# A change to a kernel

A Trainium2 kernel in raw Bass. Each change is traced through the code before it is run; then its result is given, and at the end why.

## The inputs

From the reference program:

~~~python
kernel_name = 'mk_hybrid_d1_jaxref_r8_0c0990'
~~~

The reference program's inputs, by name, type and shape:

~~~text
L0_attn_a_x: float32 [32, 256, 128]
L0_attn_a_Wq: float32 [128, 128]
L0_attn_a_bq: float32 [128]
L0_attn_a_Wk: float32 [128, 16]
L0_attn_a_bk: float32 [16]
L0_attn_a_Wv: float32 [128, 16]
L0_attn_a_bv: float32 [16]
L0_attn_a_Wo: float32 [128, 128]
L0_attn_a_bo: float32 [128]
L0_attn_b_Wqkv: float32 [384, 128]
L0_attn_b_Wproj: float32 [128, 128]
L0_attn_b_bproj: float32 [128]
L0_ffn_W_exp: float32 [128, 512]
L0_ffn_b_exp: float32 [512]
L0_ffn_up_weights: float32 [9, 256, 2, 2]
L0_ffn_up_bias: float32 [512]
L0_ffn_down_weights: float32 [9, 256, 2, 2]
L0_ffn_W_con: float32 [512, 128]
L0_ffn_b_con: float32 [128]
L0_ffn_down_bias: float32 [128]
~~~

## The kernel

This version passes the check below. Parts that the changes do not touch are left out, as marked.

~~~python
from contextlib import ExitStack
import numpy as np
import concourse.bass as bass
from concourse import mybir
F32 = mybir.dt.float32
BF16 = mybir.dt.bfloat16
ALU = mybir.AluOpType
ACT = mybir.ActivationFunctionType
AX_X = mybir.AxisListType.X
BATCH, SEQ, DIM = 32, 256, 128
HEADS, KV, HD = 16, 2, 8
HPK = HEADS // KV
# ... lines 13 to 20 stand in the diff
TPB = SEQ // P
NG = BATCH * SEQ // TOK
HID = 512
CH = HID // P
STAGES = HID.bit_length() - 1
KVW = DIM + HEADS
# ... lines 27 to 30 left out
LAG = {"P": 0, "W": 1, "F": 2, "L": 3, "G": 4}
TURNS = NG + max(LAG.values())
FULL = range(max(LAG.values()) + 1, NG)
def active(turn, stage):
    return not isinstance(turn, int) or 0 <= turn - LAG[stage] < NG
def value(eng, v):
    return v if isinstance(v, int) else eng.to_reg(v)
class Count:
    def __init__(self, sem, events, unit=1):
        self.sem, self.events, self.unit = sem, events, unit
    def after(self, turn, event):
        at = self.events.index(event)
        groups = [turn - LAG[e[0]] + (1 if k <= at else 0) for k, e in enumerate(self.events)]
        if isinstance(turn, int):
            return self.unit * sum(min(max(g, 0), NG) for g in groups)
# ... lines 46 to 58 stand in the diff
    nc, x, wq, bq, wk, bk, wv, bv, wo, bo, wqkv_t, wproj_t, bproj, w_exp, b_exp, up_w, up_b,
    down_w, w_con_t, b_con, down_b, ident_c, kvmask_c, band_c, vones_c, out,
):
    with ExitStack() as ctx:
        def sb(name, shape, dt=F32):
            return ctx.enter_context(nc.sbuf_tensor(name, shape, dt))
        def sem(name):
            return ctx.enter_context(nc.semaphore(name))
        ident = sb("ident", [P, P])
        identb = sb("identb", [P, P], BF16)
        kvmask = sb("kvmask", [P, KVW])
# ... lines 70 to 72 left out
        wq_s = sb("wq_s", [P, P])
        wkv_s = sb("wkv_s", [P, 2 * KV * HD])
        wo_s = sb("wo_s", [P, P])
        wl_s = sb("wl_s", [P, 3 * P])
        wp_s = sb("wp_s", [P, P])
        bq_s = sb("bq_s", [P, 1])
        bkv_s = sb("bkv_s", [2 * KV * HD, 1])
        bo_s = sb("bo_s", [P, P])
# ... lines 81 to 101 left out
        xs = {s: sb(f"x_{s}", [P, TILES, P]) for s in "PWFLG"}
        xn = {s: sb(f"xn_{s}", [P, TILES, P]) for s in "PWFL"}
        xb = {s: sb(f"xb_{s}", [P, TILES, P]) for s in "PWFL"}
        stats = {s: sb(f"stats_{s}", [P, TILES, 6]) for s in "PWFL"}
        mv = {s: sb(f"mv_{s}", [P, TILES, 2]) for s in "PWFL"}
        rv = {s: sb(f"rv_{s}", [P, TILES]) for s in "PWFL"}
        nm = {s: sb(f"nm_{s}", [P, TILES]) for s in "PWFL"}
        rstd = {s: sb(f"rstd_{s}", [P, TILES]) for s in "PWFL"}
# ... lines 110 to 117 stand in the diff
        probs = sb("probs", [P, 2, HPK, KV, SPAN])
        probs_t = sb("probs_t", [P, 2, HPK, P])
        o_raw = sb("o_raw", [P, 2, HPK, 32])
        recip = sb("recip", [P, 2, KV, HPK])
        o_w = sb("o_w", [P, TILES, P])
        o_wt = sb("o_wt", [P, TOK])
        hid = {s: sb(f"hid_{s}", [P, CH, TOK]) for s in "FG"}
        neg_q = sb("neg_q", [P, TOK])
        phi_q = sb("phi_q", [P, TOK])
        neg_k = sb("neg_k", [P, 2, 2, P])
        phi_k = sb("phi_k", [P, TILES, P])
        v_ext = sb("v_ext", [P, TILES, KVW])
        kvs = sb("kvs", [P, GB, KVW])
        norm = sb("norm", [P, 2, 2, HEADS])
        rnorm = sb("rnorm", [P, 2, 2, HEADS])
        o_l = sb("o_l", [P, TILES, P])
        o_lt = sb("o_lt", [P, TOK])
        ps_s = ctx.enter_context(nc.psum_tensor("ps_s", [P, 2, 512], F32))
        ps_t = ctx.enter_context(nc.psum_tensor("ps_t", [P, HPK, P], F32))
        ring = [ctx.enter_context(nc.psum_tensor(f"ring{i}", [P, 512], F32)) for i in range(4)]
        def bank(name):
            return ring[int(BANK[name])]
        consts_in = sem("consts_in")
        weights_in = sem("weights_in")
        up_in = [sem(f"up_in{n}") for n in range(STAGES)]
        down_in = [sem(f"down_in{n}") for n in range(STAGES)]
        cleared = sem("cleared")
        half_set = sem("half_set")
        consts_made = sem("consts_made")
        up_step = sem("up_step")
# ... lines 148 to 150 left out
        b1_made = sem("b1_made")
        w2_made = sem("w2_made")
        bffn_made = sem("bffn_made")
# ... lines 154 to 171 stand in the diff
        def row(ap):
            return ap.rearrange("(a n) -> a n", a=1)
        def column(ap):
# ... lines 175 to 181 left out
        def products(eng, weights, s, src, to0, to1, step, rows=P):
# ... lines 183 to 193 left out
        def _(sp):
# ... lines 195 to 208 left out
            def turn(t):
                if active(t, "P"):
                    seen = value(sp, normed.after(t - 1, "P.xn"))
                    sp.wait_ge(consts_in, 16 * 4)
                    sp.wait_ge(normed.sem, seen)
                    seen = value(sp, biased.after(t - 1, "P.xb"))
                    sp.wait_ge(consts_in, 16 * 4)
                    sp.wait_ge(biased.sem, seen)
                    sp.dma_start(xs["P"][:], x_v[t]).then_inc(x_in.sem, 16)
                if isinstance(t, int) and t == 0:
                    for dst, src in weights:
# ... lines 220 to 234 stand in the diff
                    sp.wait_ge(product.sem, seen)
                    sp.wait_ge(consts_in, 16 * 4)
# ... lines 237 to 266 stand in the diff
                turn(t)
            for t in range(FULL[-1] + 1, TURNS):
                turn(t)
            sp.wait_ge(y_out.sem, 16 * NG)
        @block.gpsimd
        def _(pool):
            nc.gpsimd.memset(half[:], -0.5).then_inc(half_set, 1)
            nc.gpsimd.memset(kv_t[:], 0.0).then_inc(cleared, 1)
            nc.gpsimd.memset(v_ext[:], 1.0).then_inc(cleared, 1)
            nc.gpsimd.memset(kx[:], 0.0).then_inc(cleared, 1)
            def normalise(t, s, freed_t, freed):
                seen = value(pool, vec.after(t, f"{s}.mv"))
                pool.wait_ge(half_set, 1)
                pool.wait_ge(vec.sem, seen)
# ... lines 281 to 295 left out
                last.then_inc(normed.sem, 1)
            def add_bias(t, s, bias, freed):
                pool.wait_ge(drained[BANK[freed]].sem, drained[BANK[freed]].after(t, freed))
                nc.gpsimd.tensor_tensor(xb[s][:], xs[s][:], bias[:].rearrange("p (a n) -> p a n", a=1)
                                        .to_broadcast([P, TILES, P]), ALU.add).then_inc(biased.sem, 1)
            def butterfly_down():
                src, dst = w2t, w2tb
                for n, s in enumerate(reversed(range(STAGES))):
                    pool.wait_ge(down_in[n], 16)
                    pool.wait_ge(down_step, 3 * n)
                    products(nc.gpsimd, down_s[:, n % SLOTS], s, src, dprod0, dprod1, down_step)
                    pool.wait_ge(down_step, 3 * n + 2)
                    nc.gpsimd.tensor_tensor(paired(dst, s), split(dprod0, s), split(dprod1, s), ALU.add
                                            ).then_inc(down_step, 1)
                    src, dst = dst, src
            def turn(t):
                if active(t, "P"):
                    normalise(t, "P", t - 1, "P.xT")
# ... lines 314 to 325 stand in the diff
                    add_bias(t, "L", bffn_s, "G.down")
# ... lines 327 to 334 stand in the diff
                turn(t)
            for t in range(FULL[-1] + 1, TURNS):
                turn(t)
        @block.tensor
        def _(pe):
            def free(t, name):
                own = drained[BANK[name]]
                at = own.events.index(name)
                value = own.after(t, name) - own.unit
                pe.wait_ge(own.sem, value)
            def transposes(t, name, src):
                for j in range(TILES):
                    last = nc.tensor.transpose(bank(name)[:, P * j:P * (j + 1)], src[:, j], ident[:])
                last.then_inc(product.sem, 1)
            def norm_transposed(t, s, made_t, made):
                name = f"{s}.xT"
                pe.wait_ge(normed.sem, normed.after(made_t, made))
                free(t, name)
                transposes(t, name, xn[made[0]])
            def scores(t, j):
# ... lines 355 to 370 stand in the diff
                pe.wait_ge(v_in.sem, v_in.after(t - 1, "P.v"))
                free(t, "W.V")
                transposes(t, "W.V", vx_t)
            def probs_transposed(t, j):
                name = f"W.T{j}"
                pe.wait_ge(probs_ready.sem, probs_ready.after(t, f"W.{j}"))
                free(t, name)
                for h in range(HPK):
                    last = nc.tensor.transpose(ps_t[:, h], probs[:, j % 2, h].rearrange("p k u -> p (k u)"), ident[:])
                last.then_inc(product.sem, 1)
# ... lines 381 to 387 stand in the diff
                    last = nc.tensor.matmul(bank(name)[32 * c:32 * c + 32, 0:HPK * 32], vx[:, j, c],
                                            probs_t[:, j % 2, :, 32 * c:32 * c + 32], start=True, stop=True)
                last.then_inc(product.sem, 1)
# ... lines 391 to 403 stand in the diff
                        last = nc.tensor.matmul(bank(name)[:, P * j:P * (j + 1)], hid[s][:, c, P * j:P * (j + 1)],
                                                w2[:, c], start=(c == 0), stop=(c == CH - 1))
                last.then_inc(product.sem, 1)
            def project(t, name, src, weights):
                free(t, name)
                for j in range(TILES):
                    last = nc.tensor.matmul(bank(name)[:, P * j:P * (j + 1)], src[:, P * j:P * (j + 1)],
# ... lines 411 to 417 stand in the diff
            def linear_kv_rows(t, m):
                name = f"L.k{m}"
                free(t, name)
                for i in range(2):
                    j = 2 * m + i
# ... lines 423 to 430 stand in the diff
                    for i in range(TPB):
                        j = TPB * b + i
                        last = nc.tensor.matmul(bank("L.kv")[:, KVW * b:KVW * (b + 1)], phi_k[:, j], v_ext[:, j],
                                                start=(i == 0), stop=(i == TPB - 1))
                last.then_inc(product.sem, 1)
# ... lines 436 to 443 stand in the diff
                    last = nc.tensor.matmul(bank(name)[:, KVW * i:KVW * (i + 1)], phi_q[:, P * j:P * (j + 1)],
                                            kvs[:, j // TPB], start=True, stop=True)
                last.then_inc(product.sem, 1)
            def turn(t):
# ... lines 448 to 524 stand in the diff
            for t in range(FULL[0]):
                turn(t)
                if t == 0:
                    pe.wait_ge(down_step, 3 * STAGES)
                    for c in range(CH):
                        last = nc.tensor.transpose(ps_t[:, c], w2tb[:, P * c:P * (c + 1)], ident[:])
                    last.then_inc(prep_product, 1)
                    pe.wait_ge(bias_step, 3 * STAGES + 1)
                    for c in range(CH):
                        last = nc.tensor.matmul(ps_t[:, CH, c:c + 1], b1rowb[:, P * c:P * (c + 1)],
                                                ident[0:1, 0:1], start=True, stop=True)
                    last.then_inc(prep_product, 1)
# ... lines 537 to 543 left out
        def _(act):
            def copy_out(t, name, dst, freed_t, freed):
                act.wait_ge(product.sem, product.after(t, name))
                act.wait_ge(product.sem, product.after(freed_t, freed))
                nc.scalar.activation(dst, bank(name)[:], ACT.Copy).then_inc(drained[BANK[name]].sem, 1)
            def gelus(t, s):
                for c in range(CH):
                    name = f"{s}.up{c}"
                    act.wait_ge(product.sem, product.after(t, name))
                    if c == 0:
                        act.wait_ge(product.sem, product.after(t - 1, f"{s}.down"))
                    nc.scalar.activation(hid[s][:, c], bank(name)[:], ACT.Gelu, bias=b1[:, c:c + 1]
                                         ).then_inc(drained[BANK[name]].sem, 1)
            def exponentials(t, j):
                act.wait_ge(drained["S"].sem, drained["S"].after(t, f"W.S{j}"))
                p = probs[:, j % 2].rearrange("p h k u -> p (h k u)")
                nc.scalar.activation(p, p, ACT.Exp).then_inc(probs_ready.sem, 1)
            def probs_out(t, j):
                name = f"W.T{j}"
                act.wait_ge(product.sem, product.after(t, name))
                act.wait_ge(product.sem, product.after(t if j >= 2 else t - 1, f"W.PV{(j - 2) % 4}"))
                nc.scalar.activation(probs_t[:, j % 2], ps_t[:], ACT.Copy).then_inc(drained["T"].sem, 1)
            def phi_parts(t, name, src, neg, e):
# ... lines 567 to 630 stand in the diff
            with act.Fori(FULL[0], FULL[-1] + 1) as t:
                turn(t)
            for t in range(FULL[-1] + 1, TURNS):
                turn(t)
        @block.vector
        def _(dve):
            def moments(t, s):
                for j in range(TILES):
                    last = nc.vector.bn_stats(stats[s][:, j], xs[s][:, j])
                last.then_inc(vec.sem, 1)
                seen, read = value(dve, vec.after(t, f"{s}.bn")), value(dve, normed.after(t - 1, f"{s}.xn"))
                dve.wait_ge(consts_in, 16 * 4)
                dve.wait_ge(vec.sem, seen)
                dve.wait_ge(normed.sem, read)
                for j in range(TILES):
                    last = nc.vector.bn_aggr(mv[s][:, j], stats[s][:, j])
                last.then_inc(vec.sem, 1)
            def residual(t, s, name, base, base_t, base_s):
                dve.wait_ge(product.sem, product.after(t, name))
                dve.wait_ge(biased.sem, biased.after(base_t, f"{base_s}.xb"))
                own = drained[BANK[name]]
                nc.vector.tensor_tensor(xs[s][:].rearrange("p j n -> p (j n)"), bank(name)[:],
                                        xb[base][:].rearrange("p j n -> p (j n)"), ALU.add).then_inc(own.sem, 1)
                if s != "G":
                    dve.wait_ge(own.sem, own.after(t, name))
                    moments(t, s)
            def shift_by_max(t, j):
                dve.wait_ge(product.sem, product.after(t, f"W.S{j}"))
                s = ps_s[:].rearrange("p a (h u) -> p (a h) u", u=SPAN)
                nc.vector.tensor_reduce(rowmax[:, j], s, AX_X, ALU.max).then_inc(vec.sem, 1)
                dve.wait_ge(vec.sem, vec.after(t, f"W.max{j}"))
                dve.wait_ge(product.sem, product.after(t if j >= 2 else t - 1, f"W.T{(j - 2) % 4}"))
                m = rowmax[:, j].rearrange("p (k h a) -> p k h a", k=KV, a=1).to_broadcast([P, KV, HPK, SPAN])
                nc.vector.tensor_tensor(probs[:, j % 2].rearrange("p h k u -> p k h u"),
                                        ps_s[:].rearrange("p k (h u) -> p k h u", u=SPAN), m, ALU.subtract
                                        ).then_inc(drained["S"].sem, 1)
            def head_outputs(t, j):
                name = f"W.PV{j}"
                own = drained[BANK[name]]
# ... lines 670 to 683 left out
            def phi(t, name, src, out_):
                dve.wait_ge(phi_exp.sem, phi_exp.after(t, name))
                nc.vector.scalar_tensor_tensor(out_, src, 0.0, out_, ALU.max, ALU.add
                                               ).then_inc(drained[BANK[name]].sem, 1)
            def linear_normalised(t, m):
# ... lines 689 to 698 left out
                nc.vector.tensor_tensor(
# ... lines 700 to 702 left out
                    ALU.mult).then_inc(drained[BANK[name]].sem, 1)
            def butterfly_up():
                src, dst = w1, w1b
                rsrc, rdst = b1row, b1rowb
                for s in range(STAGES):
                    dve.wait_ge(up_in[s], 16)
                    dve.wait_ge(up_step, 3 * s)
# ... lines 710 to 712 left out
                    dve.wait_ge(up_step, 3 * s + 2)
                    nc.vector.tensor_tensor(paired(dst, s), split(prod0, s), split(prod1, s), ALU.add
                                            ).then_inc(up_step, 1)
                    dve.wait_ge(bias_step, 3 * s + 2)
                    nc.vector.tensor_tensor(paired(rdst, s, 1), split(row0, s, 1), split(row1, s, 1), ALU.add
                                            ).then_inc(bias_step, 1)
                    src, dst = dst, src
                    rsrc, rdst = rdst, rsrc
# ... lines 721 to 775 stand in the diff
                                  .to_broadcast([P, HPK, SPAN])).then_inc(consts_made, 1)
            for t in range(FULL[0]):
                turn(t)
                if t == 0:
# ... lines 780 to 782 left out
                    nc.vector.tensor_copy(w2[:], ps_t[:, 0:CH]).then_inc(w2_made, 1)
                    nc.vector.tensor_copy(b1[:], ps_t[:, CH, 0:CH]).then_inc(b1_made, 1)
# ... lines 785 to 789 left out
N_CLEARED = 3
# ... lines 791 to 795 left out
    kvmask = np.concatenate([same, of_head], axis=1)
# ... lines 797 to 800 left out
        for kv in range(KV):
# ... lines 802 to 805 left out
_F = "L0_ffn_"
# ... lines 807 to 810 left out
    ident, kvmask, band, vones = constants()
    up = np.ascontiguousarray(a[_F + "up_weights"].transpose(0, 2, 3, 1)).reshape(STAGES, 2 * HID)
    down = np.ascontiguousarray(a[_F + "down_weights"].transpose(0, 3, 2, 1)).reshape(STAGES, 2 * HID)
# ... lines 814 to 829 left out
~~~

## The check

Each version is built for the chip and then run in the instruction-level simulator with its race detector on. The run must end, and the outputs must be finite and agree with the reference within bounds. A version can fail by a data race, a semaphore race, a deadlock, NaN or inf, wrong values, a read of memory that it has not written, or a refusal by the build. The simulator fills memory that was never written with NaN and refuses most reads of bytes that still belong to an earlier tile. The race detector takes semaphore waits and drains, with what follows from them, as order. Queue order serves between TensorE's matmuls and transposes, except in the row-tile case below; on another engine it does not order a compute instruction's write after an earlier compute instruction's read, whatever the distance. It also counts as data races, when nothing orders them, two engines on one PSUM bank and 32-partition quadrant, reads included; two matmuls from different row tiles of one tiling mode into one bank and quadrant; and two Pool instructions in which different Q7 cores both read or both write the same 16 partitions, the cores being counted from each operand's start partition. A wait on an engine's compute instruction covers its earlier compute instructions. Most reads of SBUF or PSUM bytes last written under another tensor's name are refused, padding included.

## Change 1, to the kernel above

~~~diff
--- before.py
+++ after.py
@@ -13,8 +13,8 @@
 WIN = 32
 SPAN = 2 * WIN
 PAD = WIN // 2
-PSEQ = SEQ + 2 * PAD
 P = 128
+TSPAN = P + 2 * PAD
 TILES = 4
 TOK = TILES * P
 GB = TOK // SEQ
@@ -46,13 +46,13 @@
         lag = sum(LAG[e[0]] - (1 if k <= at else 0) for k, e in enumerate(self.events))
         return turn * (self.unit * len(self.events)) - self.unit * lag
 PRODUCTS = [
-    ("W.S0", "S"), ("W.V", "0"), ("F.xT", "1"), ("F.up0", "2"), ("F.up1", "3"), ("F.up2", "0"),
-    ("F.up3", "1"), ("W.T0", "T"), ("W.S1", "S"), ("L.xT", "2"), ("W.PV0", "3"), ("F.down", "0"),
-    ("L.q", "1"), ("W.T1", "T"), ("W.S2", "S"), ("L.k0", "2"), ("L.k1", "3"), ("W.PV1", "0"),
-    ("G.xT", "1"), ("G.up0", "2"), ("G.up1", "3"), ("G.up2", "0"), ("G.up3", "1"), ("W.T2", "T"),
-    ("W.S3", "S"), ("L.kv", "2"), ("W.PV2", "3"), ("G.down", "0"), ("P.xT", "1"), ("L.out0", "2"),
-    ("L.out1", "3"), ("W.T3", "T"), ("P.q", "0"), ("P.kv", "1"), ("W.PV3", "2"), ("L.oT", "3"),
-    ("W.oT", "0"), ("L.proj", "1"), ("W.proj", "2"),
+    ("W.S0", "S"), ("L.xT", "0"), ("L.q", "1"), ("L.k0", "2"), ("L.k1", "3"), ("W.S1", "S"),
+    ("W.T0", "T"), ("L.kv", "0"), ("W.V", "1"), ("W.S2", "S"), ("W.T1", "T"), ("W.PV0", "2"),
+    ("L.out0", "3"), ("L.out1", "0"), ("W.S3", "S"), ("W.PV1", "1"), ("W.T2", "T"), ("F.xT", "2"),
+    ("F.up0", "3"), ("F.up1", "0"), ("F.up2", "1"), ("F.up3", "2"), ("P.xT", "3"), ("P.kv", "0"),
+    ("P.q", "1"), ("W.T3", "T"), ("W.PV2", "2"), ("G.xT", "3"), ("G.up0", "0"), ("G.up1", "1"),
+    ("G.up2", "2"), ("G.up3", "3"), ("W.PV3", "0"), ("F.down", "1"), ("W.oT", "2"), ("L.oT", "3"),
+    ("W.proj", "0"), ("L.proj", "1"), ("G.down", "2"),
 ]
 BANK = dict(PRODUCTS)
 def window_and_linear_attention_with_butterfly_ffn(
@@ -110,8 +110,8 @@
         nmr = {s: sb(f"nmr_{s}", [P, TILES]) for s in "PWFL"}
         x_t = {s: sb(f"xT_{s}", [P, TOK]) for s in "PFLG"}
         q_t = sb("q_t", [P, TOK])
-        kv_t = sb("kv_t", [2 * KV * HD, GB, PSEQ])
-        kx = sb("kx", [P, HEADS, GB, PSEQ])
+        kv_t = sb("kv_t", [2 * KV * HD, TILES, TSPAN])
+        kx = sb("kx", [P, HEADS, TILES * TSPAN])
         vx_t = sb("vx_t", [P, TILES, KV * SPAN])
         vx = sb("vx", [P, TILES, 4, 32])
         rowmax = sb("rowmax", [P, TILES, HEADS])
@@ -154,18 +154,18 @@
         product = Count(sem("product"), [n for n, _ in PRODUCTS])
         drained = {b: Count(sem(f"drained_{b}"), [n for n, k in PRODUCTS if k == b]) for b in "ST0123"}
         vec = Count(sem("vector_result"), [
-            "W.max0", "W.max1", "P.bn", "P.mv", "W.rs0", "W.o0", "F.bn", "F.mv", "W.max2", "W.rs1", "W.o1",
-            "W.max3", "W.rs2", "W.o2", "L.nrm0", "L.rn0", "L.nrm1", "L.rn1", "W.rs3", "W.o3",
-            "L.bn", "L.mv", "W.bn", "W.mv"])
+            "W.max0", "P.bn", "P.mv", "W.max1", "W.max2", "W.rs0", "W.o0", "L.nrm0", "L.rn0", "L.nrm1", "L.rn1",
+            "W.max3", "W.rs1", "W.o1", "W.rs2", "W.o2", "W.rs3", "W.o3", "F.bn", "F.mv",
+            "W.bn", "W.mv", "L.bn", "L.mv"])
         probs_ready = Count(sem("probs_ready"), ["W.0", "W.1", "W.2", "W.3"])
         negated = Count(sem("negated"), ["L.q", "L.k0", "L.k1"])
         phi_exp = Count(sem("phi_exp"), ["L.q", "L.k0", "L.k1"])
         pool_step = Count(sem("pool_step"), [f"{s}.{e}" for s in "PFLW" for e in ("rv", "rstd", "nm", "nmr")])
         normed = Count(sem("normed"), [f"{s}.xn" for s in "PFLW"])
-        biased = Count(sem("biased"), ["F.xb", "L.xb", "W.xb", "P.xb"])
+        biased = Count(sem("biased"), ["P.xb", "F.xb", "L.xb", "W.xb"])
         x_in = Count(sem("x_in"), ["P.x"], 16)
         kx_in = Count(sem("kx_in"), ["P.kx"], 16 * HEADS)
-        v_in = Count(sem("v_in"), ["P.v"], 16 * 4 * KV * GB)
+        v_in = Count(sem("v_in"), ["P.v"], 16 * 4 * KV)
         y_out = Count(sem("y_out"), ["G.y"], 16)
         x_v = x.rearrange("b (j p) d -> (b j) p d", p=P).rearrange("(g j) p d -> g p j d", j=TILES)
         y_v = out.rearrange("b (j p) d -> (b j) p d", p=P).rearrange("(g j) p d -> g p j d", j=TILES)
@@ -220,15 +220,10 @@
                         sp.dma_start(dst, src).then_inc(weights_in, 16)
                     for n in range(SLOTS):
                         butterfly_weights(n)
-                if active(t, "G"):
-                    seen = value(sp, drained["0"].after(t, "G.down"))
+                if active(t, "P"):
+                    seen = value(sp, drained[BANK["P.kv"]].after(t, "P.kv"))
                     sp.wait_ge(consts_in, 16 * 4)
-                    sp.wait_ge(drained["0"].sem, seen)
-                    sp.dma_start(y_v[t - LAG["G"]], xs["G"][:]).then_inc(y_out.sem, 16)
-                if active(t, "P"):
-                    seen = value(sp, drained["1"].after(t, "P.kv"))
-                    sp.wait_ge(consts_in, 16 * 4)
-                    sp.wait_ge(drained["1"].sem, seen)
+                    sp.wait_ge(drained[BANK["P.kv"]].sem, seen)
                     sp.wait_ge(cleared, N_CLEARED)
                     seen = value(sp, product.after(t, "W.V"))
                     sp.wait_ge(consts_in, 16 * 4)
@@ -237,30 +232,30 @@
                     for c in range(4):
                         for kv in range(KV):
                             r = KV * HD + kv * HD
-                            for b in range(GB):
-                                sp.dma_start(vx_t[32 * c + kv * HD:32 * c + (kv + 1) * HD, TPB * b:TPB * (b + 1),
-                                                  kv * SPAN:(kv + 1) * SPAN],
-                                             windows(kv_t[r:r + HD, b, :], 32 * c)).then_inc(v_in.sem, 16)
+                            sp.dma_start(vx_t[32 * c + kv * HD:32 * c + (kv + 1) * HD, :, kv * SPAN:(kv + 1) * SPAN],
+                                         kv_t[r:r + HD, :, 32 * c:32 * c + SPAN]).then_inc(v_in.sem, 16)
                     seen = value(sp, product.after(t, "W.S3"))
                     sp.wait_ge(consts_in, 16 * 4)
                     sp.wait_ge(product.sem, seen)
                     for h in range(HEADS):
                         kv = h // HPK
-                        sp.dma_start(kx[h * HD:(h + 1) * HD, h, :, PAD:PAD + SEQ],
-                                     kv_t[kv * HD:(kv + 1) * HD, :, PAD:PAD + SEQ]).then_inc(kx_in.sem, 16)
+                        sp.dma_start(kx[h * HD:(h + 1) * HD, h],
+                                     kv_t[kv * HD:(kv + 1) * HD].rearrange("d j n -> d (j n)")).then_inc(kx_in.sem, 16)
                 if isinstance(t, int) and t == 0:
                     for n in range(SLOTS, STAGES):
                         sp.wait_ge(bias_step, 3 * (n - SLOTS) + 2)
                         sp.wait_ge(down_step, 3 * (n - SLOTS) + 2)
                         butterfly_weights(n)
+                if active(t, "G"):
+                    seen = value(sp, drained[BANK["G.down"]].after(t, "G.down"))
+                    sp.wait_ge(consts_in, 16 * 4)
+                    sp.wait_ge(drained[BANK["G.down"]].sem, seen)
+                    sp.dma_start(y_v[t - LAG["G"]], xs["G"][:]).then_inc(y_out.sem, 16)
             def butterfly_weights(n):
                 m = STAGES - 1 - n
                 sp.dma_start(up_s[:, n % SLOTS], up_w[n:n + 1].to_broadcast([P, 2 * HID])).then_inc(up_in[n], 16)
                 sp.dma_start(down_s[:, n % SLOTS], down_w[m:m + 1].to_broadcast([P, 2 * HID])
                              ).then_inc(down_in[n], 16)
-            def windows(src, off):
-                return bass.AP(src.tensor, src.offset + off,
-                               [list(src.ap[0]), [P, TPB], [1, SPAN]])
             for t in range(FULL[0]):
                 turn(t)
             with sp.Fori(FULL[0], FULL[-1] + 1) as t:
@@ -314,12 +309,14 @@
                 if isinstance(t, int) and t == 0:
                     pool.wait_ge(weights_in, 16 * N_WEIGHTS)
                     nc.gpsimd.tensor_tensor(bffn_s[:], bcon_s[:], bdown_s[:], ALU.add).then_inc(bffn_made, 1)
-                    nc.gpsimd.tensor_tensor(xb["P"][:], xs["P"][:], bo_s[:].rearrange("p (a n) -> p a n", a=1)
-                                            .to_broadcast([P, TILES, P]), ALU.add).then_inc(biased.sem, 1)
+                    add_bias(t, "P", bo_s, "W.proj")
                     butterfly_down()
                     pool.wait_ge(bffn_made, 1)
                 if active(t, "F"):
                     normalise(t, "F", t, "L.xT")
+                if active(t, "P") and not (isinstance(t, int) and t == 0):
+                    add_bias(t, "P", bo_s, "W.proj")
+                if active(t, "F"):
                     add_bias(t, "F", bproj_s, "L.proj")
                 if active(t, "L"):
                     normalise(t, "L", t, "G.xT")
@@ -327,8 +324,6 @@
                 if active(t, "W"):
                     normalise(t, "W", t, "F.xT")
                     add_bias(t, "W", bffn_s, "F.down")
-                if active(t, "P") and not (isinstance(t, int) and t == 0):
-                    add_bias(t, "P", bo_s, "W.proj")
             for t in range(FULL[0]):
                 turn(t)
             with pool.Fori(FULL[0], FULL[-1] + 1) as t:
@@ -355,16 +350,15 @@
                 name = f"W.S{j}"
                 if j == 0:
                     pe.wait_ge(kx_in.sem, kx_in.after(t - 1, "P.kx"))
-                    pe.wait_ge(drained["0"].sem, drained["0"].after(t - 1, "P.q"))
+                    pe.wait_ge(drained[BANK["P.q"]].sem, drained[BANK["P.q"]].after(t - 1, "P.q"))
                 free(t, name)
-                b, off = j // TPB, P * (j % TPB)
                 for a in range(2):
                     nc.tensor.matmul(ps_s[:, a], identb[:], bandb[:], start=True, stop=False,
                                      skip_group_check=True)
                     for c in range(4):
                         last = nc.tensor.matmul(
                             ps_s[32 * c:32 * c + 32, a], q_t[:, P * j + 32 * c:P * j + 32 * c + 32],
-                            kx[:, HPK * a:HPK * (a + 1), b, off + 32 * c:off + 32 * c + SPAN],
+                            kx[:, HPK * a:HPK * (a + 1), TSPAN * j + 32 * c:TSPAN * j + 32 * c + SPAN],
                             start=False, stop=True, skip_group_check=True)
                 last.then_inc(product.sem, 1)
             def values_transposed(t):
@@ -381,7 +375,7 @@
             def weighted_values(t, j):
                 name = f"W.PV{j}"
                 if j == 0:
-                    pe.wait_ge(drained["0"].sem, drained["0"].after(t, "W.V"))
+                    pe.wait_ge(drained[BANK["W.V"]].sem, drained[BANK["W.V"]].after(t, "W.V"))
                 pe.wait_ge(drained["T"].sem, drained["T"].after(t, f"W.T{j}"))
                 free(t, name)
                 for c in range(4):
@@ -391,13 +385,13 @@
             def ffn_up(t, s, c):
                 name = f"{s}.up{c}"
                 if c == 0:
-                    pe.wait_ge(drained["1"].sem, drained["1"].after(t, f"{s}.xT"))
+                    pe.wait_ge(drained[BANK[f"{s}.xT"]].sem, drained[BANK[f"{s}.xT"]].after(t, f"{s}.xT"))
                 free(t, name)
                 nc.tensor.matmul(bank(name)[:], w1b[:, P * c:P * (c + 1)], x_t[s][:], start=True, stop=True
                                  ).then_inc(product.sem, 1)
             def ffn_down(t, s):
                 name = f"{s}.down"
-                pe.wait_ge(drained["1"].sem, drained["1"].after(t, f"{s}.up{CH - 1}"))
+                pe.wait_ge(drained[BANK[f"{s}.up{CH - 1}"]].sem, drained[BANK[f"{s}.up{CH - 1}"]].after(t, f"{s}.up{CH - 1}"))
                 free(t, name)
                 for j in range(TILES):
                     for c in range(CH):
@@ -411,7 +405,7 @@
                                             weights[:], start=True, stop=True)
                 last.then_inc(product.sem, 1)
             def linear_q(t):
-                pe.wait_ge(drained["2"].sem, drained["2"].after(t, "L.xT"))
+                pe.wait_ge(drained[BANK["L.xT"]].sem, drained[BANK["L.xT"]].after(t, "L.xT"))
                 free(t, "L.q")
                 nc.tensor.matmul(bank("L.q")[:], wl_s[:, 0:P], x_t["L"][:], start=True, stop=True
                                  ).then_inc(product.sem, 1)
@@ -423,8 +417,16 @@
                     last = nc.tensor.matmul(bank(name)[:, 2 * P * i:2 * P * (i + 1)], x_t["L"][:, P * j:P * (j + 1)],
                                             wl_s[:, P:3 * P], start=True, stop=True)
                 last.then_inc(product.sem, 1)
+            def attention_inputs(t):
+                pe.wait_ge(drained[BANK["P.xT"]].sem, drained[BANK["P.xT"]].after(t, "P.xT"))
+                free(t, "P.kv")
+                nc.tensor.matmul(bank("P.kv")[0:2 * KV * HD, :], wkv_s[:], x_t["P"][:], start=True, stop=True
+                                 ).then_inc(product.sem, 1)
+                free(t, "P.q")
+                nc.tensor.matmul(bank("P.q")[:], wq_s[:], x_t["P"][:], start=True, stop=True
+                                 ).then_inc(product.sem, 1)
             def linear_state(t):
-                pe.wait_ge(drained["3"].sem, drained["3"].after(t, "L.k1"))
+                pe.wait_ge(drained[BANK["L.k1"]].sem, drained[BANK["L.k1"]].after(t, "L.k1"))
                 pe.wait_ge(cleared, N_CLEARED)
                 free(t, "L.kv")
                 for b in range(GB):
@@ -436,8 +438,8 @@
             def linear_out(t, m):
                 name = f"L.out{m}"
                 if m == 0:
-                    pe.wait_ge(drained["1"].sem, drained["1"].after(t, "L.q"))
-                    pe.wait_ge(drained["2"].sem, drained["2"].after(t, "L.kv"))
+                    pe.wait_ge(drained[BANK["L.q"]].sem, drained[BANK["L.q"]].after(t, "L.q"))
+                    pe.wait_ge(drained[BANK["L.kv"]].sem, drained[BANK["L.kv"]].after(t, "L.kv"))
                 free(t, name)
                 for i in range(2):
                     j = 2 * m + i
@@ -448,77 +450,64 @@
                 w, f, l, g, p = (active(t, s) for s in "WFLGP")
                 if w:
                     scores(t, 0)
+                if l:
+                    norm_transposed(t, "L", t - 1, "F.xn")
+                    linear_q(t)
+                    linear_kv_rows(t, 0)
+                    linear_kv_rows(t, 1)
+                if w:
+                    scores(t, 1)
+                    probs_transposed(t, 0)
+                if l:
+                    linear_state(t)
+                if w:
                     values_transposed(t)
+                    scores(t, 2)
+                    probs_transposed(t, 1)
+                    weighted_values(t, 0)
+                if l:
+                    linear_out(t, 0)
+                    linear_out(t, 1)
+                if w:
+                    scores(t, 3)
+                    weighted_values(t, 1)
+                    probs_transposed(t, 2)
                 if f:
                     norm_transposed(t, "F", t - 1, "W.xn")
                     if isinstance(t, int) and t == LAG["F"]:
-                        pe.wait_ge(up_step, 3 * STAGES)
                         pe.wait_ge(w2_made, 1)
                     for c in range(CH):
                         ffn_up(t, "F", c)
-                if w:
-                    probs_transposed(t, 0)
-                    scores(t, 1)
-                if l:
-                    norm_transposed(t, "L", t - 1, "F.xn")
-                if w:
-                    weighted_values(t, 0)
-                if f:
-                    ffn_down(t, "F")
-                if l:
-                    linear_q(t)
-                if w:
-                    probs_transposed(t, 1)
-                    scores(t, 2)
-                if l:
-                    linear_kv_rows(t, 0)
-                    linear_kv_rows(t, 1)
-                if w:
-                    weighted_values(t, 1)
+                if p:
+                    norm_transposed(t, "P", t, "P.xn")
+                    attention_inputs(t)
+                if w:
+                    probs_transposed(t, 3)
+                    weighted_values(t, 2)
                 if g:
                     norm_transposed(t, "G", t - 1, "L.xn")
                     for c in range(CH):
                         ffn_up(t, "G", c)
                 if w:
-                    probs_transposed(t, 2)
-                    scores(t, 3)
-                if l:
-                    linear_state(t)
-                if w:
-                    weighted_values(t, 2)
-                if g:
-                    ffn_down(t, "G")
-                if p:
-                    norm_transposed(t, "P", t, "P.xn")
-                if l:
-                    linear_out(t, 0)
-                    linear_out(t, 1)
-                if w:
-                    probs_transposed(t, 3)
-                if p:
-                    pe.wait_ge(drained["1"].sem, drained["1"].after(t, "P.xT"))
-                    free(t, "P.q")
-                    nc.tensor.matmul(bank("P.q")[:], wq_s[:], x_t["P"][:], start=True, stop=True
-                                     ).then_inc(product.sem, 1)
-                    free(t, "P.kv")
-                    nc.tensor.matmul(bank("P.kv")[0:2 * KV * HD, :], wkv_s[:], x_t["P"][:], start=True, stop=True
-                                     ).then_inc(product.sem, 1)
-                if w:
                     weighted_values(t, 3)
-                if l:
-                    pe.wait_ge(drained["3"].sem, drained["3"].after(t, "L.out1"))
-                    free(t, "L.oT")
-                    transposes(t, "L.oT", o_l)
+                if f:
+                    ffn_down(t, "F")
                 if w:
                     pe.wait_ge(vec.sem, vec.after(t, "W.o3"))
                     free(t, "W.oT")
                     transposes(t, "W.oT", o_w)
                 if l:
-                    pe.wait_ge(drained["3"].sem, drained["3"].after(t, "L.oT"))
+                    pe.wait_ge(drained[BANK["L.out1"]].sem, drained[BANK["L.out1"]].after(t, "L.out1"))
+                    free(t, "L.oT")
+                    transposes(t, "L.oT", o_l)
+                if w:
+                    pe.wait_ge(drained[BANK["W.oT"]].sem, drained[BANK["W.oT"]].after(t, "W.oT"))
+                    project(t, "W.proj", o_wt, wo_s)
+                if l:
+                    pe.wait_ge(drained[BANK["L.oT"]].sem, drained[BANK["L.oT"]].after(t, "L.oT"))
                     project(t, "L.proj", o_lt, wp_s)
-                if w:
-                    pe.wait_ge(drained["0"].sem, drained["0"].after(t, "W.oT"))
-                    project(t, "W.proj", o_wt, wo_s)
+                if g:
+                    ffn_down(t, "G")
             pe.wait_ge(consts_in, 16 * 4)
             pe.wait_ge(consts_made, 2)
             pe.wait_ge(weights_in, 16 * N_WEIGHTS)
@@ -567,64 +556,66 @@
                 nc.scalar.activation(neg, src, ACT.Relu, scale=-1.0).then_inc(negated.sem, 1)
                 act.wait_ge(negated.sem, negated.after(t, name))
                 nc.scalar.activation(e, neg, ACT.Exp, scale=-1.0).then_inc(phi_exp.sem, 1)
+            def linear_parts(t):
+                act.wait_ge(product.sem, product.after(t, "L.q"))
+                act.wait_ge(product.sem, product.after(t - 1, "L.out1"))
+                phi_parts(t, "L.q", bank("L.q")[:], neg_q[:], phi_q[:])
+                for m in range(2):
+                    name = f"L.k{m}"
+                    kv = bank(name)[:].rearrange("p (j n) -> p j n", j=2)
+                    act.wait_ge(product.sem, product.after(t, name))
+                    if m == 0:
+                        act.wait_ge(product.sem, product.after(t - 1, "L.kv"))
+                        act.wait_ge(cleared, N_CLEARED)
+                    nc.scalar.activation(v_ext[:, 2 * m:2 * m + 2, 0:DIM], kv[:, :, P:2 * P], ACT.Copy)
+                    phi_parts(t, name, kv[:, :, 0:P], neg_k[:, m], phi_k[:, 2 * m:2 * m + 2])
+            def attention_inputs_out(t):
+                act.wait_ge(product.sem, product.after(t, "P.kv"))
+                act.wait_ge(kx_in.sem, kx_in.after(t - 1, "P.kx"))
+                act.wait_ge(v_in.sem, v_in.after(t - 1, "P.v"))
+                act.wait_ge(cleared, N_CLEARED)
+                for i, (to, first) in enumerate(((PAD, 0), (0, P - PAD))):
+                    last = nc.scalar.activation(
+                        kv_t[:].rearrange("p (b i) n -> p b i n", i=TPB)[:, :, i, to:to + P + PAD],
+                        bank("P.kv")[0:2 * KV * HD].rearrange("p (b n) -> p b n", b=GB)[:, :, first:first + P + PAD],
+                        ACT.Identity, bias=bkv_s[:])
+                last.then_inc(drained[BANK["P.kv"]].sem, 1)
+                act.wait_ge(product.sem, product.after(t, "P.q"))
+                act.wait_ge(product.sem, product.after(t, "W.S3"))
+                nc.scalar.activation(q_t[:], bank("P.q")[:], ACT.Identity, bias=bq_s[:]
+                                     ).then_inc(drained[BANK["P.q"]].sem, 1)
             def turn(t):
                 w, f, l, g, p = (active(t, s) for s in "WFLGP")
+                if l:
+                    copy_out(t, "L.xT", x_t["L"][:], t - 1, "L.k1")
+                    linear_parts(t)
+                if w:
+                    exponentials(t, 0)
+                    probs_out(t, 0)
+                    exponentials(t, 1)
+                    probs_out(t, 1)
+                    exponentials(t, 2)
+                    probs_out(t, 2)
                 if f:
                     copy_out(t, "F.xT", x_t["F"][:], t - 1, f"F.up{CH - 1}")
+                if w:
+                    exponentials(t, 3)
+                if f:
                     if isinstance(t, int) and t == LAG["F"]:
                         act.wait_ge(b1_made, 1)
                     gelus(t, "F")
-                if w:
-                    exponentials(t, 0)
-                    probs_out(t, 0)
-                if l:
-                    copy_out(t, "L.xT", x_t["L"][:], t - 1, "L.k1")
-                if w:
-                    exponentials(t, 1)
-                if l:
-                    act.wait_ge(product.sem, product.after(t, "L.q"))
-                    act.wait_ge(product.sem, product.after(t - 1, "L.out1"))
-                    phi_parts(t, "L.q", bank("L.q")[:], neg_q[:], phi_q[:])
-                if w:
-                    probs_out(t, 1)
-                if l:
-                    for m in range(2):
-                        name = f"L.k{m}"
-                        kv = bank(name)[:].rearrange("p (j n) -> p j n", j=2)
-                        act.wait_ge(product.sem, product.after(t, name))
-                        if m == 0:
-                            act.wait_ge(product.sem, product.after(t - 1, "L.kv"))
-                            act.wait_ge(cleared, N_CLEARED)
-                        nc.scalar.activation(v_ext[:, 2 * m:2 * m + 2, 0:DIM], kv[:, :, P:2 * P], ACT.Copy)
-                        phi_parts(t, name, kv[:, :, 0:P], neg_k[:, m], phi_k[:, 2 * m:2 * m + 2])
-                if w:
-                    exponentials(t, 2)
+                if p:
+                    copy_out(t, "P.xT", x_t["P"][:], t - 1, "P.q")
+                    attention_inputs_out(t)
+                if w:
+                    probs_out(t, 3)
                 if g:
                     copy_out(t, "G.xT", x_t["G"][:], t - 1, f"G.up{CH - 1}")
                     gelus(t, "G")
                 if w:
-                    probs_out(t, 2)
-                    exponentials(t, 3)
-                if p:
-                    copy_out(t, "P.xT", x_t["P"][:], t - 1, "P.kv")
-                if w:
-                    probs_out(t, 3)
-                if p:
-                    act.wait_ge(product.sem, product.after(t, "P.q"))
-                    act.wait_ge(product.sem, product.after(t, "W.S3"))
-                    nc.scalar.activation(q_t[:], bank("P.q")[:], ACT.Identity, bias=bq_s[:]
-                                         ).then_inc(drained[BANK["P.q"]].sem, 1)
-                    act.wait_ge(product.sem, product.after(t, "P.kv"))
-                    act.wait_ge(kx_in.sem, kx_in.after(t - 1, "P.kx"))
-                    act.wait_ge(v_in.sem, v_in.after(t - 1, "P.v"))
-                    act.wait_ge(cleared, N_CLEARED)
-                    nc.scalar.activation(kv_t[:, :, PAD:PAD + SEQ],
-                                         bank("P.kv")[0:2 * KV * HD].rearrange("p (b n) -> p b n", b=GB),
-                                         ACT.Identity, bias=bkv_s[:]).then_inc(drained[BANK["P.kv"]].sem, 1)
+                    copy_out(t, "W.oT", o_wt[:], t - 1, "W.proj")
                 if l:
                     copy_out(t, "L.oT", o_lt[:], t - 1, "L.proj")
-                if w:
-                    copy_out(t, "W.oT", o_wt[:], t - 1, "W.proj")
             act.wait_ge(weights_in, 16 * N_WEIGHTS)
             for t in range(FULL[0]):
                 turn(t)
@@ -721,55 +712,56 @@
                 assert src is w1b
                 dve.wait_ge(bias_step, 3 * STAGES)
                 nc.vector.tensor_tensor(b1rowb[:], b1rowb[:], upb_row[:], ALU.add).then_inc(bias_step, 1)
+            def values_out(t):
+                own = drained[BANK["W.V"]]
+                dve.wait_ge(product.sem, product.after(t, "W.V"))
+                dve.wait_ge(product.sem, product.after(t - 1, "W.PV3"))
+                nc.vector.tensor_copy(vx[:].rearrange("p j c r -> p (j c r)"), bank("W.V")[:]
+                                      ).then_inc(own.sem, 1)
+            def linear_state_out(t):
+                dve.wait_ge(product.sem, product.after(t, "L.kv"))
+                dve.wait_ge(product.sem, product.after(t - 1, "L.out1"))
+                nc.vector.tensor_tensor(
+                    kvs[:], bank("L.kv")[:, 0:GB * KVW].rearrange("p (b n) -> p b n", b=GB),
+                    kvmask[:].rearrange("p (a n) -> p a n", a=1).to_broadcast([P, GB, KVW]), ALU.mult
+                ).then_inc(drained[BANK["L.kv"]].sem, 1)
             def turn(t):
                 w, f, l, g, p = (active(t, s) for s in "WFLGP")
                 if w:
                     shift_by_max(t, 0)
-                    own = drained[BANK["W.V"]]
-                    dve.wait_ge(product.sem, product.after(t, "W.V"))
-                    dve.wait_ge(product.sem, product.after(t - 1, "W.PV3"))
-                    nc.vector.tensor_copy(vx[:].rearrange("p j c r -> p (j c r)"), bank("W.V")[:]
-                                          ).then_inc(own.sem, 1)
-                    shift_by_max(t, 1)
+                if l:
+                    phi(t, "L.q", bank("L.q")[:], phi_q[:])
+                    for m in range(2):
+                        phi(t, f"L.k{m}", bank(f"L.k{m}")[:].rearrange("p (j n) -> p j n", j=2)[:, :, 0:P],
+                            phi_k[:, 2 * m:2 * m + 2])
                 if p:
                     dve.wait_ge(x_in.sem, x_in.after(t, "P.x"))
                     moments(t, "P")
                 if w:
+                    shift_by_max(t, 1)
+                if l:
+                    linear_state_out(t)
+                if w:
+                    values_out(t)
+                    shift_by_max(t, 2)
                     head_outputs(t, 0)
+                if l:
+                    linear_normalised(t, 0)
+                    linear_normalised(t, 1)
+                if w:
+                    shift_by_max(t, 3)
+                    head_outputs(t, 1)
+                    head_outputs(t, 2)
+                    head_outputs(t, 3)
                 if f:
                     residual(t, "F", "F.down", "W", t - 1, "W")
-                if l:
-                    phi(t, "L.q", bank("L.q")[:], phi_q[:])
-                if w:
-                    shift_by_max(t, 2)
-                if l:
-                    for m in range(2):
-                        phi(t, f"L.k{m}", bank(f"L.k{m}")[:].rearrange("p (j n) -> p j n", j=2)[:, :, 0:P],
-                            phi_k[:, 2 * m:2 * m + 2])
-                if w:
-                    head_outputs(t, 1)
-                    shift_by_max(t, 3)
-                if l:
-                    dve.wait_ge(product.sem, product.after(t, "L.kv"))
-                    dve.wait_ge(product.sem, product.after(t - 1, "L.out1"))
-                    nc.vector.tensor_tensor(
-                        kvs[:], bank("L.kv")[:, 0:GB * KVW].rearrange("p (b n) -> p b n", b=GB),
-                        kvmask[:].rearrange("p (a n) -> p a n", a=1).to_broadcast([P, GB, KVW]), ALU.mult
-                    ).then_inc(drained[BANK["L.kv"]].sem, 1)
-                if w:
-                    head_outputs(t, 2)
+                if w:
+                    residual(t, "W", "W.proj", "P", t - 1, "P")
+                if l:
+                    residual(t, "L", "L.proj", "F", t - 1, "F")
                 if g:
                     dve.wait_ge(y_out.sem, y_out.after(t - 1, "G.y"))
                     residual(t, "G", "G.down", "L", t - 1, "L")
-                if l:
-                    linear_normalised(t, 0)
-                    linear_normalised(t, 1)
-                if w:
-                    head_outputs(t, 3)
-                if l:
-                    residual(t, "L", "L.proj", "F", t - 1, "F")
-                if w:
-                    residual(t, "W", "W.proj", "P", t - 1, "P")
             dve.wait_ge(consts_in, 16 * 4)
             nc.vector.tensor_copy(identb[:], ident[:]).then_inc(consts_made, 1)
             nc.vector.tensor_copy(bandb[:], band[:].rearrange("p (a u) -> p a u", a=1)
~~~

### Trace

1. The hunks in order:
 - Constants: `TSPAN` = 160 replaces `PSEQ`; `PRODUCTS` is reordered and its banks reassigned.
 - `kv_t` becomes [32, 4, 160] and `kx` [128, 16, 640].
 - Counts: `vec` and `biased` are reordered (P.xb now first); `v_in` is 16·4·KV.
 - SP: fewer V DMAs, flat K DMAs, the G store moved last.
 - Pool: P.xb moved after F's normalise, with `add_bias` also at t = 0.
 - PE: new turn order, banks named through `BANK`, `attention_inputs` with P.kv before P.q, the `up_step` wait dropped.
 - ACT: new order; `kv_t` written by two activations.
 - DVE: new order; the residuals go F, W, L, G instead of F, G, L, W.

2. Is the new K/V layout the same data? For i = 0, columns 16..159 take tokens 0..143 of the batch. For i = 1, columns 0..143 take tokens 112..255. Columns 0..15 of even tiles and 144..159 of odd tiles stay zero from the memset. Scores read `TSPAN * j + 32 * c` for 64 columns: for j = 3, c = 3 that is 576..639 of 640. Column x of tile i is token 128i + x − 16, the old window. The V DMAs number 4·2 = 8, matching `16 * 4 * KV`; K sends 640 elements on each side. Only the second activation increments, and a wait on it covers the first. The layout is sound.

3. Does the PE issue order equal `PRODUCTS`? W.S0, L.xT, L.q, L.k0, L.k1, W.S1, W.T0, L.kv, W.V, W.S2, W.T1, W.PV0, L.out0, L.out1, W.S3, W.PV1, W.T2, F.xT, F.up0..3, P.xT, P.kv, P.q, W.T3, W.PV2, G.xT, G.up0..3, W.PV3, F.down, W.oT, L.oT, W.proj, L.proj, G.down. It matches entry by entry. `free` makes each use of a bank wait for the previous drain, so ACT and DVE increments on one `drained` semaphore are serialised through PE.

4. Does the DVE order match `vec`? max0, P.bn, P.mv, max1, max2, rs0, o0, nrm0..rn1, max3, rs1..o3, F, W, L. It matches. The bodies of `head_outputs` and `linear_normalised` are partly left out.

5. Is there a cycle at startup? At t = 0, `add_bias(t, "P", bo_s, "W.proj")` waits on bank 0's count: P.kv contributes 1 and W.proj 0, so the value is 1. P.kv(0) needs P.xn(0), which Pool made earlier, and ACT's drain, which needs `weights_in`, sent earlier by SP. SP's W.V(0) and W.S3(0) waits are 0. The butterfly comes afterwards. It proceeds. The dropped `up_step` wait is implied, since `w2_made` is set by DVE in the t = 0 block; the line calling the butterfly there is left out.

6. Is there a cycle in a middle turn? F.up2 (bank 1) needs PV1 drained, which follows max3 on DVE, which needs W.S3, issued before. PV2 needs F.up3 drained by ACT; ACT reaches it after exp3, which needs max3. G.up2 needs PV2 drained. L.proj needs F.down drained. Pool's normalise F and P.xb wait on turn t's PE and DVE work, none of which waits on Pool's later work in turn t. No cycle appears.

7. `x_t["P"]` is now last read by P.q, and `copy_out(..., "P.q")` follows that. `q_t` waits W.S3; scores wait the drain of P.q at t−1. These hold.

8. Next, the residual writes to `xs[s]` against Pool's read of `xs[s]` in `add_bias`. `residual` waits only for `biased.after(base_t, f"{base_s}.xb")`, the bias event of the base stream. For s = F the base is W: W.xb(t−1) is last in Pool's turn, so it covers F.xb(t−1).

9. For s = W the base is P. P.xb(t−1) now precedes W.xb(t−1), the reader of `xs["W"]`, so this wait alone no longer covers it. Does another? DVE runs residual F before it in the same turn, and that waits W.xb(t−1). W has an earlier group from t = 2 to NG, and F is active from 2 to NG+1. The earlier DVE wait closes it on every turn.

10. For s = L the base is F: F.xb(t−1) precedes L.xb(t−1) in Pool, so the wait does not cover the reader of `xs["L"]`. In the old order residual G, waiting L.xb(t−1), ran before residual L. It now runs after. Does residual F's wait on W.xb(t−1) close it? From t = 4 to NG+1, yes: F is active and W.xb(t−1) follows L.xb(t−1).

11. The last L turn: NG = 32·256/512 = 16, so L is active through t = 18, while F is active only through t = 17. At t = 18, DVE skips residuals F and W and goes to residual L. Its value is `biased.after(17, "F.xb")`: P 16, F 16, L 17−3 = 14, W min(16, 16) = 16, total 62. Pool's increments by then: F.xb(17) is number 62 and L.xb(17), group 14, is number 63. So the wait passes before L.xb(17) is known complete.

12. Is L.xb(17) ordered by some other path? Residual L at 18 also waits the L.proj product. PE in turn 18 waits F.xn(17) and L.xn(17); both precede L.xb(17) in Pool. W is inactive at 17 and 18, so no W.xn or W.xb follows. Pool's next instruction is normalise L(18), which itself waits L.mv(18), after the write. ACT and the bank drains take nothing from L.xb(17). L.xb(17) starts after the drain of G.down(17) by DVE, which orders only its start. SP's G store does not wait on `biased`. So the Pool read of `xs["L"]` and the DVE write by residual L at t = 18 have no order between them. Normalise L(17)'s own accesses are covered through G.xT(18).

13. The G wait `biased.after(17, "L.xb")` comes only after residual L at t = 18, too late to order the write. In time Pool probably finishes first, so values would likely be right, but between these two instructions the detector counts only semaphore waits and drains, with what follows from them, and it applies to every schedule.

14. No deadlock, layout error or unwritten read was found in the printed lines. The expected first failure is the unordered pair on `xs["L"]`: Pool's `add_bias(17, "L")` read and DVE's `residual(18, "L")` write, in the drain turns.

Verdict before the run: it fails with a data race (chance of passing: 8 in 100).

### Result

The version failed with a data race.

~~~text
RaceCondition: Single-core race (core 0)
WRITE(x_L) without proper synchronization with prior op READ(x_L) which is Pool instruction #622, but this WRITE is only synchronized with Pool instructions through #621.
Prior Instruction I-913 :  PL TensorTensor wait:S[drained_2]>=123 out=[dt.float32@xb_L_set:[[512, 128], [1, 512]]] in=[dt.float32@x_L_set:[[512, 128], [1, 512]], dt.float32@bffn_s_set:[[128, 128], [0, 4], [1, 128]]] op=AluOpType.add  update:S[biased]++1
Current Instruction I-4175 : DVE TensorTensor wait:S[biased]>=62 out=[dt.float32@x_L_set:[[512, 128], [1, 512]]] in=[dt.float32@ring1_set:[[512, 128], [1, 512]], dt.float32@xb_F_set:[[512, 128], [1, 512]]] op=AluOpType.add  update:S[drained_1]++1
~~~

## Trying a fix

Steps 10 to 12 found this fault: DVE's write I-4175 is residual L(18), whose wait `S[biased]>=62` stops at F.xb(17). Pool's read #622, I-913, is L.xb(17), increment 63. Moving residual G behind residual L exposed it; the repair can name L.xb.

~~~diff
--- before.py
+++ after.py
@@ -759,5 +759,5 @@
                     residual(t, "W", "W.proj", "P", t - 1, "P")
                 if l:
-                    residual(t, "L", "L.proj", "F", t - 1, "F")
+                    residual(t, "L", "L.proj", "F", t - 1, "L")
                 if g:
                     dve.wait_ge(y_out.sem, y_out.after(t - 1, "G.y"))
~~~

The last argument only names the awaited bias event; `xb["F"]` is still the operand. At turn 18 the wait becomes 16 + 16 + 15 + 16 = 63, covering both L.xb(17) and the earlier F.xb(17). L.xb(17) needs only turn-17 work, so no cycle arises; in earlier turns residual F already waits past it. The writes of `xs["W"]` and `xs["F"]` stay covered. The remaining risk is a fault in turns 18 or 19 that the stop hid. Chance of passing: 92 in 100.

The patched version passed the check.

The pass confirms that a wait for 63 removes the reported pair and that no later turn hid another fault; the patched version was not run on a chip. The patch cures the fault. It gives up only the overlap of residual L(18) with L.xb(17), since earlier turns already had that order. Residual W still relies on residual F's earlier wait for W.xb(t−1); naming `"W"` there would make it stand alone.

## Why change 1 failed

Only waits or drains, with what follows from them, order Pool's read before DVE's write; that rule comes from the stated check, and the message names the missing order. Before the change, residual G ran ahead of residual L and its wait for L.xb(t−1) protected the write in the drain turn as well. The Trainium skill's architecture page calls unsynced concurrent access a real hazard. Whether DVE would overtake Pool on a chip was not tested.

The trace in hindsight. Steps 8 to 12 decided it. The closing of residual W in step 9 and of residual L up to t = 17 in step 10 recount correctly. Step 5 rested on a left-out line for the `butterfly_up` call, and step 4 on partly left-out bodies; the pass of the patched version settles for the simulator the doubts about deadlock and layout in steps 2 to 6. Step 13's "Pool probably finishes first" is a timing guess, not run.

To carry over. When instructions that carry waits are reordered on one engine, list for each overwrite every reader of the target on other engines and check which wait covers it, also in drain turns where a neighbouring stage, whose wait covered it, is inactive.
